# A change to a kernel

A Trainium2 kernel in raw Bass for eight cores. Each change is traced through the code before it is run; then its result is given, and at the end why.

## The inputs

From the reference program:

~~~python
kernel_name = 'mk_flamingo_gated_d1_seqx_r8_f29c62'
~~~

The reference program's inputs, by name, type and shape, before any split over the cores:

~~~text
x: float32 [16, 128, 128]
ctx_1024: float32 [16, 77, 128]
g_xattn: float32 [1]
g_ffn: float32 [1]
L0_xattn_Wq: float32 [128, 128]
L0_xattn_Wkv: float32 [128, 256]
L0_xattn_Wproj: float32 [128, 128]
L0_xattn_q_gamma: float32 [8]
L0_xattn_k_gamma: float32 [8]
L0_ffn_Wg: float32 [128, 8]
L0_ffn_bg: float32 [8]
L0_ffn_W1: float32 [8, 128, 512]
L0_ffn_b1: float32 [8, 512]
L0_ffn_W3: float32 [8, 128, 512]
L0_ffn_b3: float32 [8, 512]
L0_ffn_W2: float32 [8, 512, 128]
L0_ffn_b2: float32 [8, 128]
~~~

## The kernel

This version passes the check below. Parts that the changes do not touch are left out, as marked.

~~~python
import numpy as np
import concourse.bass as bass
from concourse import mybir
from concourse.alu_op_type import AluOpType as ALU
from contextlib import ExitStack
CORES = 8
BATCHES = 16
NB = BATCHES // CORES
P = 128
D = 128
T = NB * P
HEADS = 16
HD = D // HEADS
KEYS = 77
KP = KEYS + 1
FF = 512
EXPERTS = 8
FB = FF // P
UNITS = EXPERTS * FB
EW = 3 * FF
SLOT = 32
ROWG = P // SLOT
BLK = HEADS // ROWG
VPITCH = SLOT + HD
NK = NB * KEYS
LN_EPS, RMS_EPS, TOP_EPS = 1e-5, 1e-6, 1e-6
PAIRS = UNITS // 2
EP = FB // 2
LAG = 3
FFB = 4
NCH = 2
A_COLS = dict(wkv=2 * D, ctxT=NB * KP, wq=D, xT=T)
B_COLS = dict(gq=HD, gk=HD, bg=EXPERTS, iota=EXPERTS, sel_e=EXPERTS, wg=EXPERTS, b1=UNITS, b3=UNITS, b2=D,
              wp=D)
def places(cols):
    at, start = {}, 0
    for name, width in cols.items():
        at[name] = slice(start, start + width)
        start += width
    return at, start
A_AT, A_W = places(A_COLS)
B_AT, B_W = places(B_COLS)
XT_AT, WP_AT = A_AT["xT"].start, B_AT["wp"].start
ON_VECTOR = (1, 2)
EARLY = 3
WARM = dict(start=12, norm=8, ln=3, var=2, x2=6)
FIRST_STEPS, STEPS = 5, 3
ADDED = (6, 7, 9, 11, 13)
def piece(k):
    return slice(k * FF, (k + 1) * FF)
def build(nc, in_a, in_b, in_g, in_w, out):
    f32, f32r, u32 = mybir.dt.float32, mybir.dt.float32r, mybir.dt.uint32
    ACT, AX = mybir.ActivationFunctionType, mybir.AxisListType
    with ExitStack() as stack:
        def sb(name, shape, dt=f32):
            return stack.enter_context(nc.sbuf_tensor(name, shape, dt))
        def sem(name):
            return stack.enter_context(nc.semaphore(name))
# ... lines 59 to 64 left out
        wp = wp_sb[:, :]
        b1, b3 = (b_sb[:, B_AT[n]] for n in ("b1", "b3"))
        b2_twice = b_sb[0:2 * EXPERTS, B_AT["b2"]]
        sel_e_raw = b_sb[0:2 * EXPERTS, B_AT["sel_e"]]
        gates = sb("gates", [P, 2])
        w_raw = sb("w_raw", [P, EXPERTS, EW])
        w_hi, w_lo = sb("w_hi", [P, EXPERTS, 2 * FF], f32r), sb("w_lo", [P, EXPERTS, 2 * FF], f32r)
        sel_e = sb("sel_e", [2 * EXPERTS, EXPERTS], f32r)
        ident_sb = sb("ident_sb", [P, P])
        ident = ident_sb[:, :]
# ... lines 75 to 80 left out
        wc, pad = sb("wc", [P, D]), sb("pad", [P, 1])
        bias_q, bias_k = sb("bias_q", [P, 1]), sb("bias_k", [P, 1])
        ksq, kln, ky, kt, kg, kn = (sb(n, [P, NK]) for n in ("ksq", "kln", "ky", "kt", "kg", "kn"))
        xsq, qsq, qln, qy, qt, qg, qS = (
            sb(n, [P, NB, P]) for n in ("xsq", "qsq", "qln", "qy", "qt", "qg", "qS"))
        kbd = sb("kbd", [P, NB, BLK, KEYS])
        m_t, mS = sb("m_t", [P, NB, P]), sb("mS", [P, NB, P], f32r)
        va, ones = sb("va", [KEYS, NB, ROWG, BLK * VPITCH]), sb("ones", [KEYS, BLK * VPITCH])
        probs = sb("probs", [KEYS, NB, ROWG, BLK * P])
        rden, oT = sb("rden", [P, NB, P]), sb("oT", [P, NB, P])
        wpg, wpc, wsum, wmean = sb("wpg", [P, D]), sb("wpc", [P, D]), sb("wsum", [P, 1]), sb("wmean", [P, 1])
        csq, xn = sb("csq", [P, NB, D + 1]), sb("xn", [P, NB, D])
        eps_root, neg_half = sb("eps_root", [P, 1]), sb("neg_half", [P, 1])
        csum, rx = sb("csum", [P, NB]), sb("rx", [P, NB])
        x2 = sb("x2", [P, NB, P])
        x2h, x2l = sb("x2h", [P, T], f32r), sb("x2l", [P, T], f32r)
# ... lines 97 to 99 left out
        e12, cw = sb("e12", [P, NB, 2, EXPERTS]), sb("cw", [P, NB, EXPERTS])
        c_st = sb("c_st", [P, NB, 2 * EXPERTS], f32r)
        cT = sb("cT", [2 * EXPERTS, T], f32r)
        cbc = sb("cbc", [P, EXPERTS // 2, 2 * T])
        hf = sb("hf", [P, FFB, 2 * T])
        yt, acc = sb("yt", [P, 2, T]), sb("acc", [P, T])
        bank = [stack.enter_context(nc.psum_tensor(f"bank{i}", [P, 512], f32)) for i in range(8)]
        cm_ps, xc_ps, q_ps, k_ps = bank[0][:, 0:D], bank[7][:, 0:T], [bank[1][:, 0:P], bank[2][:, 0:P]], bank[3][:, 0:NK]
        msq_ps, msk_ps, v_ps = [bank[4][:, 0:P], bank[5][:, 0:P]], bank[6][:, 0:NK], bank[0][0:KEYS, 0:T]
# ... lines 109 to 111 left out
        o_ps = [bank[1][:, 0:P], bank[4][:, 0:P]]
        den_ps = [bank[1][:, P:2 * P], bank[2][:, 0:P]]
        c_eps, c_ps = [bank[7][:, 0:D + 1], bank[5][:, 0:D + 1]], [bank[7][:, 0:D], bank[5][:, 0:D]]
        x2T_ps = [bank[1][:, 0:P], bank[3][:, 0:P]]
        x1_ps = bank[6][:, 0:T]
        lg_ps = bank[2][:, 0:NB * EXPERTS]
        cT_ps, base_ps = bank[3][0:2 * EXPERTS, 0:T], bank[3][:, 0:T]
# ... lines 119 to 122 left out
        y_ps = [bank[6 + e % 2][:, 0:T] for e in range(EXPERTS - 1)] + [up[PAIRS - 3][:, 0:T]]
        a_in, xT_in, b_in, wp_in, g_in, out_done = (
            sem(n) for n in ("a_in", "xT_in", "b_in", "wp_in", "g_in", "out_done"))
        w_in = [sem(f"w_in{e}") for e in range(EXPERTS)]
        hi_done = [sem(f"hi_done{e}") for e in range(EXPERTS)]
        lo_done = [sem(f"lo_done{e}") for e in range(EXPERTS)]
        init, one_done, id_done, half_done, mt_init, pool_init, center_done, head_done, row_done, pick_done, sel_done, tanh_done = (
            sem(n) for n in ("init", "one_done", "id_done", "half_done", "mt_init", "pool_init", "center_done", "head_done", "row_done", "pick_done", "sel_done",
                             "tanh_done"))
        dve_step = sem("dve_step")
# ... lines 133 to 136 left out
        kln_done, ky_done, kt_done, kg_done, ku_done, kn_done, kbd_done = (
            sem(n) for n in ("kln_done", "ky_done", "kt_done", "kg_done", "ku_done", "kn_done", "kbd_done"))
# ... lines 139 to 146 left out
        wpg_done, wpc_done = sem("wpg_done"), sem("wpc_done")
        c_full, csum_done, rx_done, xn_done, x2T_full, x1_full, x1_done, x2_done = (
            sem(n) for n in ("c_full", "csum_done", "rx_done", "xn_done", "x2T_full", "x1_full", "x1_done", "x2_done"))
        x2h_done, x2l_done, lg_full, lg_done, ex_done, route_step = (
            sem(n) for n in ("x2h_done", "x2l_done", "lg_full", "lg_done", "ex_done", "route_step"))
        cT_full, cT_done, base_full = (sem(n) for n in ("cT_full", "cT_done", "base_full"))
        up_full, gate_full, silu_done, h_done, down_done = (
            sem(n) for n in ("up_full", "gate_full", "silu_done", "h_done", "down_done"))
        cbc_full, cbc_done, y_read, acc_done, out_ready = (
            sem(n) for n in ("cbc_full", "cbc_done", "y_read", "acc_done", "out_ready"))
        ROUTED = 14
        block = stack.enter_context(nc.Block())
        def nth(b, j):
            return b * ROWG + j
        def rows(r):
            return slice(SLOT * r, SLOT * (r + 1))
        def half(h):
            return slice(2 * SLOT * h, 2 * SLOT * (h + 1))
        def cols(i):
            return slice(P * i, P * (i + 1))
        def before(t):
            return t - 3 if t in (3, 4) else t - 2
        @block.sync
        def _(sp):
            sp.dma_start(a_sb[:, 0:XT_AT], in_a[:, 0:XT_AT]).then_inc(a_in, 16)
            sp.dma_start(a_sb[:, XT_AT:A_W], in_a[:, XT_AT:A_W]).then_inc(xT_in, 16)
            sp.dma_start(b_sb[:, :], in_b[:, 0:WP_AT]).then_inc(b_in, 16)
            for i in range(BLK):
                sp.dma_start(wp_sb[rows(i), :], in_b[:, WP_AT:B_W].rearrange("(r i d) c -> i r d c", r=ROWG, i=BLK)[i]
                             ).then_inc(wp_in, 16)
            for e in range(EXPERTS):
                sp.dma_start(w_raw[:, e, :], in_w[e, :, :]).then_inc(w_in[e], 16)
            sp.wait_ge(out_ready, NB)
            sp.dma_start(out, acc[:, :]).then_inc(out_done, 16)
            sp.wait_ge(out_done, 16)
        @block.gpsimd
        def _(pool):
            def split_lo(e, k):
                pool.wait_ge(hi_done[e], k + 1)
                s = piece(k)
                nc.gpsimd.tensor_tensor(w_lo[:, e, s], w_raw[:, e, s], w_hi[:, e, s].bitcast(f32),
                                        ALU.subtract).then_inc(lo_done[e], 1)
            nc.gpsimd.memset(ident, 1.0).then_inc(one_done, 1)
            pool.wait_ge(one_done, 1)
            nc.gpsimd.affine_select(ident, ident, [[-1, P]], ALU.is_equal, 0.0, base=0, channel_multiplier=1).then_inc(id_done, 1)
            nc.gpsimd.memset(neg_half[:, :], -0.5).then_inc(half_done, 1)
            nc.gpsimd.memset(m_t[:, :, :], 0.0).then_inc(mt_init, 1)
            nc.gpsimd.memset(va[:, :, :, :], 0.0).then_inc(pool_init, 1)
            nc.gpsimd.memset(ones[:, :], 0.0).then_inc(pool_init, 1)
            pool.wait_ge(pool_init, 2)
            nc.gpsimd.memset(ones[:, :].rearrange("p (i s) -> p i s", i=BLK)[:, :, 0:HD], 1.0).then_inc(pool_init, 1)
            pool.wait_ge(ky_done, 1)
            nc.gpsimd.tensor_tensor(kt[:, :], ky[:, :], ky[:, :], ALU.mult).then_inc(kt_done, 1)
            for b in range(NB):
                pool.wait_ge(qy_done, b + 1)
                nc.gpsimd.tensor_tensor(qt[:, b, :], qy[:, b, :], qy[:, b, :], ALU.mult).then_inc(qt_done, 1)
            pool.wait_ge(kn_done, 1)
            pool.wait_ge(row_done, 1)
            nc.gpsimd.tensor_tensor(kbd[:, 1, :, :], kn[:, KEYS:NK].unsqueeze(1).to_broadcast([P, BLK, KEYS]),
                                    of_row[:, :].unsqueeze(2).to_broadcast([P, BLK, KEYS]), ALU.mult).then_inc(kbd1_done, 1)
            for k in range(NCH):
                split_lo(0, k)
            pool.wait_ge(hi_done[2], NCH)
            for k in range(NCH):
                split_lo(1, k)
            pool.wait_ge(half_done, 1)
            for b in range(NB):
                pool.wait_ge(csum_done, b + 1)
                nc.gpsimd.tensor_tensor(rx[:, b:b + 1], csum[:, b:b + 1], neg_half[:, :], ALU.pow).then_inc(rx_done, 1)
            pool.wait_ge(x2l_done, NB)
            for e in range(2, EXPERTS):
                for k in range(NCH):
                    split_lo(e, k)
        @block.scalar
        def _(act):
            act.dma_start(gates[:, :], in_g).then_inc(g_in, 16)
            nc.scalar.preload_act_table_set("exp_and_others")
            act.wait_ge(g_in, 16)
            nc.scalar.activation(gates[:, :], gates[:, :], ACT.Tanh).then_inc(tanh_done, 1)
            nc.scalar.preload_act_table_set("natural_log_exp_and_others")
            def split_hi(e, k):
                act.wait_ge(w_in[e], 16)
                s = piece(k)
                nc.scalar.copy(w_hi[:, e, s], w_raw[:, e, s]).then_inc(hi_done[e], 1)
            act.wait_ge(k_full, 1)
            nc.scalar.activation(ksq[:, :], k_ps, ACT.Square).then_inc(ksq_done, 1)
            act.wait_ge(xc_full, 1)
            nc.scalar.activation(xsq[:, :, :].rearrange("p b t -> p (b t)"), xc_ps, ACT.Square).then_inc(xsq_done, 1)
            for b in range(NB):
                act.wait_ge(q_full, b + 1)
                nc.scalar.activation(qsq[:, b, :], q_ps[b], ACT.Square).then_inc(qsq_done, 1)
            act.wait_ge(init, 3)
            act.wait_ge(msk_full, 1)
            nc.scalar.activation(kln[:, :], msk_ps, ACT.Ln, bias=bias_k[:, 0:1]).then_inc(kln_done, 1)
# ... lines 241 to 250 left out
            act.wait_ge(pool_init, 1)
            act.wait_ge(v_full, 1)
            for b in range(NB):
                nc.scalar.copy(va[:, b, :, :].rearrange("p i (r s) -> p r i s", r=ROWG)[:, :, :, 0:HD],
                               v_ps[:, cols(b)].rearrange("p (r i d) -> p r i d", r=ROWG, i=BLK)).then_inc(v_done, 1)
            act.wait_ge(b_in, 16)
            nc.scalar.copy(sel_e[:, :], sel_e_raw).then_inc(sel_done, 1)
            for k in range(NCH):
                split_hi(0, k)
            def prob(b, r):
                act.wait_ge(score_full, nth(b, r) + 1)
                nc.scalar.activation(probs[:, b, r, :], score[b][r][0:KEYS, :], ACT.Exp).then_inc(probs_done, 1)
            def max_rows(h):
                act.wait_ge(mT_full, h + 1)
                nc.scalar.copy(mS[half(h), 0, :], mT_ps[0][half(h), :]).then_inc(mS_done, 1)
            max_rows(0)
            prob(0, 0)
# ... lines 268 to 270 left out
            for r in range(ROWG):
                prob(1, r)
            def square(b):
                act.wait_ge(c_full, b + 1)
                nc.scalar.activation(csq[:, b, :], c_eps[b], ACT.Square, accum_out=csum[:, b:b + 1]).then_inc(csum_done, 1)
            def x2_high(b):
                act.wait_ge(x2T_full, b + 1)
                nc.scalar.copy(x2h[:, cols(b)], x2T_ps[b]).then_inc(x2h_done, 1)
            square(0)
            x2_high(0)
            square(1)
            x2_high(1)
            act.wait_ge(lg_done, 1)
            nc.scalar.activation(ex[:, :, :], lg[:, :, :], ACT.Exp).then_inc(ex_done, 1)
            nc.scalar.preload_act_table_set("silu_and_others")
            def silu(t):
                act.wait_ge(up_full, t + 1)
                if t >= FFB:
                    act.wait_ge(down_done, t - FFB + 1)
                for k in range(2):
                    nc.scalar.activation(hf[:, t % FFB, k * T:(k + 1) * T], up[t][:, k * T:(k + 1) * T], ACT.Silu,
                                         bias=b1[:, 2 * t + k:2 * t + k + 1]).then_inc(silu_done, 1)
            def broadcast(g):
                act.wait_ge(cbc_full, g + 1)
                nc.scalar.copy(cbc[:, g, :], cbc_ps[g % 2][:, :]).then_inc(cbc_done, 1)
            late = [(e, k) for e in range(EARLY, EXPERTS) for k in range(NCH)]
            for t in range(PAIRS):
                silu(t)
                if t == 4:
                    act.wait_ge(cT_full, 1)
                    nc.scalar.copy(cT[:, :], cT_ps).then_inc(cT_done, 1)
                if 5 <= t < 5 + EXPERTS // 2:
                    broadcast(t - 5)
                if late:
                    split_hi(*late.pop(0))
        @block.vector
        def _(dve):
            ve = nc.vector
            steps = [0]
            def link(ins):
                steps[0] += 1
                ins.then_inc(dve_step, 1)
                dve.wait_ge(dve_step, steps[0])
            def hold():
                return ve.memset(pad[:, :], 0.0)
# ... lines 316 to 333 left out
            dve.wait_ge(cm_full, 1)
            ve.tensor_tensor(wc[:, :], wq, cm_ps, ALU.subtract).then_inc(wc_done, 1)
            dve.wait_ge(b_in, 16)
            link(ve.scalar_tensor_tensor(out=gam[:, :], in0=gk, scalar=-0.5 * float(HD) ** -0.5, in1=gq,
                                         op0=ALU.mult, op1=ALU.mult))
            link(ve.tensor_tensor(gam[:, :], gam[:, :], of_dim[:, :], ALU.mult))
            link(ve.tensor_reduce(gcol[:, :], gam[:, :], AX.X, ALU.add))
            def scale_q(b):
                dve.wait_ge(qy_done, b + 1)
                ve.scalar_tensor_tensor(out=qg[:, b, :], in0=q_ps[b], scalar=-0.5, in1=qy[:, b, :],
                                        op0=ALU.mult, op1=ALU.mult).then_inc(qg_done, 1)
            def refine_q(b):
                dve.wait_ge(qt_done, b + 1)
                ve.scalar_tensor_tensor(out=msq_ps[b], in0=msq_ps[b], scalar=RMS_EPS * LN_EPS, in1=qt[:, b, :],
                                        op0=ALU.add, op1=ALU.mult).then_inc(qu_done, 1)
                dve.wait_ge(qg_done, b + 1)
                dve.wait_ge(qu_done, b + 1)
                ve.scalar_tensor_tensor(out=qS[:, b, :], in0=msq_ps[b], scalar=-3.0, in1=qg[:, b, :],
                                        op0=ALU.add, op1=ALU.mult).then_inc(qS_done, 1)
            dve.wait_ge(ky_done, 1)
            ve.scalar_tensor_tensor(out=kg[:, :], in0=k_ps, scalar=gcol[:, 0:1], in1=ky[:, :],
                                    op0=ALU.mult, op1=ALU.mult).then_inc(kg_done, 1)
            scale_q(0)
            dve.wait_ge(kt_done, 1)
            ve.scalar_tensor_tensor(out=msk_ps, in0=msk_ps, scalar=RMS_EPS, in1=kt[:, :],
                                    op0=ALU.add, op1=ALU.mult).then_inc(ku_done, 1)
            dve.wait_ge(kg_done, 1)
            dve.wait_ge(ku_done, 1)
            ve.scalar_tensor_tensor(out=kn[:, :], in0=msk_ps, scalar=-3.0, in1=kg[:, :],
                                    op0=ALU.add, op1=ALU.mult).then_inc(kn_done, 1)
            refine_q(0)
            dve.wait_ge(kn_done, 1)
            ve.tensor_tensor(kbd[:, 0, :, :], kn[:, 0:KEYS].unsqueeze(1).to_broadcast([P, BLK, KEYS]),
                             of_row[:, :].unsqueeze(2).to_broadcast([P, BLK, KEYS]), ALU.mult).then_inc(kbd_done, 1)
            scale_q(1)
            refine_q(1)
            dve.wait_ge(mt_init, 1)
            def largest(b, r):
                dve.wait_ge(max_full[b], r + 1)
                ve.tensor_reduce(m_t[:, b, SLOT * r:SLOT * r + BLK],
                                 max_ps[b][r][:, 0:BLK * KEYS].rearrange("p (i t) -> p i t", i=BLK),
                                 AX.X, ALU.max, negate=True).then_inc(max_done[b], 1)
            largest(0, 0)
            largest(0, 1)
# ... lines 378 to 384 left out
            def divide(b):
                dve.wait_ge(den_full, b + 1)
                if b == 0:
                    dve.wait_ge(o_full, 1)
                ve.reciprocal(rden[:, b, :], den_ps[b]).then_inc(rden_done, 1)
                dve.wait_ge(rden_done, b + 1)
                dve.wait_ge(o_full, b + 1)
                ve.tensor_tensor(oT[:, b, :], o_ps[b], rden[:, b, :], ALU.mult).then_inc(oT_done, 1)
            def hi(e):
                dve.wait_ge(w_in[e], 16)
                for k in range(NCH):
                    ve.tensor_copy(w_hi[:, e, piece(k)], w_raw[:, e, piece(k)]).then_inc(hi_done[e], 1)
            hi(1)
            dve.wait_ge(tanh_done, 1)
            dve.wait_ge(wp_in, 16 * BLK)
            ve.tensor_scalar(wpg[:, :], wp, gates[:, 0:1], None, ALU.mult).then_inc(wpg_done, 1)
            dve.wait_ge(wpg_done, 1)
            link(ve.tensor_reduce(wsum[:, :], wpg[:, :], AX.X, ALU.add))
            link(ve.tensor_scalar(wmean[:, :], wsum[:, :], 1.0 / D, None, ALU.mult))
            ve.tensor_scalar(wpc[:, :], wpg[:, :], wmean[:, 0:1], None, ALU.subtract).then_inc(wpc_done, 1)
            divide(0)
            hi(2)
            divide(1)
            def normed(b):
                dve.wait_ge(rx_done, b + 1)
                ve.tensor_scalar(xn[:, b, :], c_ps[b], rx[:, b:b + 1], float(D) ** 0.5, ALU.mult, ALU.mult).then_inc(xn_done, 1)
            def x2_copy(b):
                dve.wait_ge(x2h_done, b + 1)
                ve.tensor_copy(x2[:, b, :], x2T_ps[b]).then_inc(x2_done, 1)
            def x2_low(b):
                dve.wait_ge(x2h_done, b + 1)
                ve.tensor_tensor(x2l[:, cols(b)], x2T_ps[b], x2h[:, cols(b)].bitcast(f32),
                                 ALU.subtract).then_inc(x2l_done, 1)
            normed(0)
            x2_low(0)
            x2_copy(0)
            normed(1)
            x2_low(1)
            x2_copy(1)
            dve.wait_ge(lg_full, NB)
            link(ve.tensor_tensor(lg[:, :, :], lg_ps.rearrange("p (b e) -> p b e", b=NB),
                                  bg.unsqueeze(1).to_broadcast([P, NB, EXPERTS]), ALU.add))
            link(ve.tensor_reduce(r4[:, :], lg[:, :, :], AX.X, ALU.max))
            ve.tensor_tensor(lg[:, :, :], lg[:, :, :], r4[:, :].unsqueeze(2).to_broadcast([P, NB, EXPERTS]),
                             ALU.subtract).then_inc(lg_done, 1)
            dve.wait_ge(x1_full, 1)
            ve.tensor_copy(acc[:, :], x1_ps).then_inc(x1_done, 1)
            routed = [0]
            def route(ins):
                routed[0] += 1
                ins.then_inc(route_step, 1)
            def wide(ap, n):
                return ap.unsqueeze(2).to_broadcast([P, NB, n])
            def each_batch(op):
                hold()
                for b in range(NB):
                    ins = op(b)
                return ins
            def after_exp():
                dve.wait_ge(ex_done, 1)
                return ve.tensor_reduce(s4[:, :], ex[:, :, :], AX.X, ALU.add)
# ... lines 446 to 468 left out
            def router_steps(n):
                for _ in range(min(n, len(router))):
                    if routed[0]:
                        dve.wait_ge(route_step, routed[0])
                    route(router.pop(0)())
            def hidden(t):
                dve.wait_ge(gate_full, t + 1)
                for k in range(2):
                    dve.wait_ge(silu_done, 2 * t + k + 1)
                    s = slice(k * T, (k + 1) * T)
                    ve.scalar_tensor_tensor(out=hf[:, t % FFB, s], in0=gate[t][:, s],
                                            scalar=b3[:, 2 * t + k:2 * t + k + 1], in1=hf[:, t % FFB, s],
                                            op0=ALU.add, op1=ALU.mult).then_inc(h_done, 1)
                router_steps(STEPS)
            def weigh_last():
                dve.wait_ge(down_done, PAIRS)
                dve.wait_ge(acc_done, EXPERTS - 1)
                last, halves = (EXPERTS - 1) % 2, [cols(b) for b in range(NB)]
                for s in halves:
                    ve.tensor_tensor(yt[:, last, s], y_ps[-1][:, s], cbc[:, EXPERTS // 2 - 1, T:2 * T][:, s],
                                     ALU.mult).then_inc(y_read, 1)
                dve.wait_ge(acc_done, EXPERTS)
                for b, s in enumerate(halves):
                    dve.wait_ge(y_read, EXPERTS + b)
                    ve.tensor_tensor(acc[:, s], acc[:, s], yt[:, last, s], ALU.add).then_inc(out_ready, 1)
            def weigh(e):
                dve.wait_ge(down_done, EP * (e + 1))
                dve.wait_ge(cbc_done, e // 2 + 1)
                if e >= 2:
                    dve.wait_ge(acc_done, e)
                ve.tensor_tensor(yt[:, e % 2, :], y_ps[e], cbc[:, e // 2, e % 2 * T:(e % 2 + 1) * T],
                                 ALU.mult).then_inc(y_read, 1)
            def add(e):
                dve.wait_ge(y_read, e + 1)
                dve.wait_ge(acc_done, e + 1)
                ve.tensor_tensor(acc[:, :], acc[:, :], yt[:, e % 2, :], ALU.add).then_inc(acc_done, 1)
            router_steps(FIRST_STEPS)
            for t in range(PAIRS):
                hidden(t)
                if t == 5:
                    dve.wait_ge(base_full, 1)
                    dve.wait_ge(x1_done, 1)
                    ve.tensor_tensor(acc[:, :], base_ps, acc[:, :], ALU.add).then_inc(acc_done, 1)
                if t in ADDED:
                    weigh(ADDED.index(t))
                    add(ADDED.index(t))
            weigh(EXPERTS - 3)
            add(EXPERTS - 3)
            weigh(EXPERTS - 2)
            add(EXPERTS - 2)
            weigh_last()
        @block.tensor
        def _(pe):
            def three(dst, a_hi, a_lo, b_hi, b_lo, start=True, stop=True):
                nc.tensor.matmul(dst, a_hi, b_hi, start=start, stop=False)
                nc.tensor.matmul(dst, a_lo, b_hi, start=False, stop=False)
                return nc.tensor.matmul(dst, a_hi, b_lo, start=False, stop=stop)
            def mm(dst, a, b, start=True, stop=True, **more):
                return nc.tensor.matmul(dst, a, b, start=start, stop=stop, **more)
            def warm(n, into):
                for _ in range(n):
                    nc.tensor.matmul(into[:, 0:2 * P], filler[:, 0:P], filler[:, :], start=True, stop=True)
# ... lines 531 to 553 left out
            def largest(b, r):
                mm(max_ps[b][r][:, 0:BLK * KEYS], qS[rows(r), b, :],
                   kbd[rows(r), b, :, :].rearrange("p i t -> p (i t)")).then_inc(max_full[b], 1)
            def turn_half(h):
                seen = slice(0, 2 * SLOT * (h + 1))
                nc.tensor.transpose(mT_ps[0][seen, :], m_t[:, 0, seen], ident).then_inc(mT_full, 1)
            def scores(b, groups):
                for i in range(BLK):
                    for r in groups:
                        mm(score[b][r][0:KEYS, cols(i)], kbd[rows(r), b, i, :], qS[rows(r), b, :],
                           start=(i == 0), stop=False, skip_group_check=True)
            def less_max(b, groups):
                for i in range(BLK):
                    for r in groups:
                        ins = mm(score[b][r][0:KEYS, cols(i)],
                                 pick[rows(r), i:i + 1].to_broadcast([SLOT, KEYS]), mS[rows(r), b, :],
                                 start=False, stop=True, skip_group_check=True)
                        if i == BLK - 1:
                            ins.then_inc(score_full, 1)
            def weighted(b, r):
                for i in range(BLK):
                    ins = mm(o_ps[b][rows(i), :], va[:, b, i, rows(r)], probs[:, b, r, cols(i)],
                             start=(r == 0), stop=(r == ROWG - 1), skip_group_check=True)
                if r == ROWG - 1:
                    ins.then_inc(o_full, 1)
# ... lines 579 to 584 left out
            def centered(b):
                mm(c_ps[b], xT[:, cols(b)], center[:, :], stop=False, skip_group_check=True)
                mm(c_eps[b][:, D:D + 1], mean_w[:, :], eps_root[:, :], start=False, skip_group_check=True)
                pe.wait_ge(oT_done, b + 1)
                pe.wait_ge(wpc_done, 1)
                mm(c_ps[b], oT[:, b, :], wpc[:, :], start=False, skip_group_check=True).then_inc(c_full, 1)
            def turn_x2(b):
                pe.wait_ge(xn_done, b + 1)
                nc.tensor.transpose(x2T_ps[b], xn[:, b, :], ident).then_inc(x2T_full, 1)
            def logits(b):
                pe.wait_ge(x2_done, b + 1)
                mm(lg_ps[:, b * EXPERTS:(b + 1) * EXPERTS], x2[:, b, :], wg).then_inc(lg_full, 1)
# ... lines 597 to 604 left out
            pe.wait_ge(v_done, NB)
            pe.wait_ge(max_done[0], 2)
            turn_half(0)
            largest(1, 1)
            largest(1, 2)
            pe.wait_ge(max_done[1], 1)
            largest(1, 3)
            pe.wait_ge(pick_done, 1)
            pe.wait_ge(mS_done, 1)
            less_max(0, (0, 1))
            pe.wait_ge(max_done[0], ROWG)
            turn_half(1)
            scores(0, (2, 3))
# ... lines 618 to 637 left out
            centered(0)
            pe.wait_ge(wpg_done, 1)
            mm(x1_ps, ident, xT, stop=False)
            mm(x1_ps[:, cols(0)], wpg[:, :], oT[:, 0, :], start=False, stop=False)
            warm(WARM["ln"], bank[0])
            turn_x2(0)
            warm(WARM["var"], bank[0])
            centered(1)
            mm(x1_ps[:, cols(1)], wpg[:, :], oT[:, 1, :], start=False).then_inc(x1_full, 1)
            warm(WARM["x2"], bank[0])
            turn_x2(1)
            pe.wait_ge(x2h_done, NB)
            pe.wait_ge(x2l_done, NB)
            def up_gate(t):
                e = t // EP
                if t % EP == 0:
                    pe.wait_ge(hi_done[e], NCH)
                    pe.wait_ge(lo_done[e], NCH)
                for m, (dst, full) in enumerate(((up[t], up_full), (gate[t], gate_full))):
                    if t == PAIRS - 1:
                        pe.wait_ge(cbc_done, EXPERTS // 2)
                    elif t > 2:
                        pe.wait_ge(h_done if m else silu_done, 2 * before(t) + 2)
                    for k in range(2):
                        c = m * FF + (2 * (t % EP) + k) * P
                        ins = three(dst[:, k * T:(k + 1) * T], w_hi[:, e, c:c + P], w_lo[:, e, c:c + P],
                                    x2h[:, :], x2l[:, :])
                    ins.then_inc(full, 1)
            def down(t):
                e = t // EP
                if t == 0:
                    pe.wait_ge(x1_done, 1)
                if t % EP == 0 and e == EXPERTS - 1:
                    pe.wait_ge(silu_done, 2 * (PAIRS - 3) + 2)
                elif t % EP == 0 and e >= 2:
                    pe.wait_ge(y_read, e - 1)
                for k in range(2):
                    pe.wait_ge(h_done, 2 * t + k + 1)
                    f = 2 * (t % EP) + k
                    c = 2 * FF + f * P
                    ins = mm(y_ps[e], w_raw[:, e, c:c + P], hf[:, t % FFB, k * T:(k + 1) * T],
                             start=(f == 0), stop=(f == FB - 1))
                ins.then_inc(down_done, 1)
            def weights(g):
                for k in range(2):
                    ins = mm(cbc_ps[g % 2][:, k * T:(k + 1) * T],
                             sel_e[:, 2 * g + k:2 * g + k + 1].to_broadcast([2 * EXPERTS, P]), cT[:, :])
                ins.then_inc(cbc_full, 1)
            up_gate(0)
            logits(0)
# ... lines 688 to 713 left out
_PROGRAM = {}
def program():
    if "nc" not in _PROGRAM:
# ... lines 717 to 719 left out
        args = [nc.dram_tensor(n, s, f32, kind="ExternalInput").ap() for n, s in shapes.items()]
        out = nc.dram_tensor("out_T", (D, T), f32, kind="ExternalOutput").ap()
# ... lines 722 to 728 left out
    def rows(a, n=P):
        return np.repeat(np.asarray(a).reshape(1, -1), n, axis=0)
    def tall(a):
        a = np.asarray(a)
        return np.concatenate([a, np.zeros((P - a.shape[0], a.shape[1]), np.float32)], axis=0)
    def blocks(a):
        return np.asarray(a).reshape(UNITS, P).T
    def turned(a):
        return a.transpose(2, 0, 1).reshape(D, -1)
# ... lines 738 to 759 left out
~~~

## The check

Each version is built for the chip and then run in the instruction-level simulator with its race detector on. The run must end, and the outputs must be finite and agree with the reference within bounds. A version can fail by a data race, a semaphore race, a deadlock, NaN or inf, wrong values, a read of memory that it has not written, or a refusal by the build. The simulator fills memory that was never written with NaN and refuses most reads of bytes that still belong to an earlier tile.

## Change 1, to the kernel above

~~~diff
--- before.py
+++ after.py
@@ -28,7 +28,7 @@
 EP = FB // 2
 LAG = 3
 FFB = 4
-NCH = 2
+NCH = 3
 A_COLS = dict(wkv=2 * D, ctxT=NB * KP, wq=D, xT=T)
 B_COLS = dict(gq=HD, gk=HD, bg=EXPERTS, iota=EXPERTS, sel_e=EXPERTS, wg=EXPERTS, b1=UNITS, b3=UNITS, b2=D,
               wp=D)
@@ -41,9 +41,12 @@
 A_AT, A_W = places(A_COLS)
 B_AT, B_W = places(B_COLS)
 XT_AT, WP_AT = A_AT["xT"].start, B_AT["wp"].start
-ON_VECTOR = (1, 2)
-EARLY = 3
-WARM = dict(start=12, norm=8, ln=3, var=2, x2=6)
+LATE = 4
+POOL_FIRST = [(2, 2), (3, 0), (3, 1), (3, 2)]
+POOL_LO = {2: (4, 0), 3: (4, 1), 4: (5, 0), 5: (5, 1), 6: (6, 0), 7: (6, 1), 8: (7, 0), 9: (7, 1)}
+VECTOR_LO = {6: (4, 2), 8: (5, 2), 10: (6, 2), 12: (7, 2)}
+HB, LEAD, TAIL = 4, 2, 2
+WARM = dict(start=12, norm=18, on=3, sq=5, xn=5, x2=3)
 FIRST_STEPS, STEPS = 5, 3
 ADDED = (6, 7, 9, 11, 13)
 def piece(k):
@@ -68,7 +71,7 @@
         sel_e_raw = b_sb[0:2 * EXPERTS, B_AT["sel_e"]]
         gates = sb("gates", [P, 2])
         w_raw = sb("w_raw", [P, EXPERTS, EW])
-        w_hi, w_lo = sb("w_hi", [P, EXPERTS, 2 * FF], f32r), sb("w_lo", [P, EXPERTS, 2 * FF], f32r)
+        w_hi, w_lo = sb("w_hi", [P, EXPERTS - 1, EW], f32r), sb("w_lo", [P, EXPERTS - 1, EW], f32r)
         sel_e = sb("sel_e", [2 * EXPERTS, EXPERTS], f32r)
         ident_sb = sb("ident_sb", [P, P])
         ident = ident_sb[:, :]
@@ -81,12 +84,14 @@
         wc, pad = sb("wc", [P, D]), sb("pad", [P, 1])
         bias_q, bias_k = sb("bias_q", [P, 1]), sb("bias_k", [P, 1])
         ksq, kln, ky, kt, kg, kn = (sb(n, [P, NK]) for n in ("ksq", "kln", "ky", "kt", "kg", "kn"))
-        xsq, qsq, qln, qy, qt, qg, qS = (
-            sb(n, [P, NB, P]) for n in ("xsq", "qsq", "qln", "qy", "qt", "qg", "qS"))
+        early = sb("early", [P, 3, NB, P])
+        xsq, qsq, qln = (early[:, i, :, :] for i in range(3))
+        qy, qt, qg, qS = (sb(n, [P, NB, P]) for n in ("qy", "qt", "qg", "qS"))
         kbd = sb("kbd", [P, NB, BLK, KEYS])
         m_t, mS = sb("m_t", [P, NB, P]), sb("mS", [P, NB, P], f32r)
         va, ones = sb("va", [KEYS, NB, ROWG, BLK * VPITCH]), sb("ones", [KEYS, BLK * VPITCH])
-        probs = sb("probs", [KEYS, NB, ROWG, BLK * P])
+        wide = sb("wide", [P, NB * ROWG, BLK * P])
+        probs = wide[0:KEYS, :, :].rearrange("p (b r) t -> p b r t", b=NB)
         rden, oT = sb("rden", [P, NB, P]), sb("oT", [P, NB, P])
         wpg, wpc, wsum, wmean = sb("wpg", [P, D]), sb("wpc", [P, D]), sb("wsum", [P, 1]), sb("wmean", [P, 1])
         csq, xn = sb("csq", [P, NB, D + 1]), sb("xn", [P, NB, D])
@@ -100,9 +105,9 @@
         e12, cw = sb("e12", [P, NB, 2, EXPERTS]), sb("cw", [P, NB, EXPERTS])
         c_st = sb("c_st", [P, NB, 2 * EXPERTS], f32r)
         cT = sb("cT", [2 * EXPERTS, T], f32r)
-        cbc = sb("cbc", [P, EXPERTS // 2, 2 * T])
-        hf = sb("hf", [P, FFB, 2 * T])
-        yt, acc = sb("yt", [P, 2, T]), sb("acc", [P, T])
+        cbc, hf = wide[:, 0:EXPERTS // 2, :], wide[:, EXPERTS // 2:EXPERTS // 2 + FFB, :]
+        hh, hl = sb("hh", [P, HB, 2 * T], f32r), sb("hl", [P, HB, 2 * T], f32r)
+        yt, acc = early[:, 0:2, :, :].rearrange("p e b t -> p e (b t)"), early[:, 2, :, :].rearrange("p b t -> p (b t)")
         bank = [stack.enter_context(nc.psum_tensor(f"bank{i}", [P, 512], f32)) for i in range(8)]
         cm_ps, xc_ps, q_ps, k_ps = bank[0][:, 0:D], bank[7][:, 0:T], [bank[1][:, 0:P], bank[2][:, 0:P]], bank[3][:, 0:NK]
         msq_ps, msk_ps, v_ps = [bank[4][:, 0:P], bank[5][:, 0:P]], bank[6][:, 0:NK], bank[0][0:KEYS, 0:T]
@@ -126,6 +131,7 @@
         w_in = [sem(f"w_in{e}") for e in range(EXPERTS)]
         hi_done = [sem(f"hi_done{e}") for e in range(EXPERTS)]
         lo_done = [sem(f"lo_done{e}") for e in range(EXPERTS)]
+        last_lo_done = sem("last_lo_done")
         init, one_done, id_done, half_done, mt_init, pool_init, center_done, head_done, row_done, pick_done, sel_done, tanh_done = (
             sem(n) for n in ("init", "one_done", "id_done", "half_done", "mt_init", "pool_init", "center_done", "head_done", "row_done", "pick_done", "sel_done",
                              "tanh_done"))
@@ -150,8 +156,8 @@
         x2h_done, x2l_done, lg_full, lg_done, ex_done, route_step = (
             sem(n) for n in ("x2h_done", "x2l_done", "lg_full", "lg_done", "ex_done", "route_step"))
         cT_full, cT_done, base_full = (sem(n) for n in ("cT_full", "cT_done", "base_full"))
-        up_full, gate_full, silu_done, h_done, down_done = (
-            sem(n) for n in ("up_full", "gate_full", "silu_done", "h_done", "down_done"))
+        up_full, gate_full, silu_done, h_done, hh_done, hl_done, hl_tail, down_done = (
+            sem(n) for n in ("up_full", "gate_full", "silu_done", "h_done", "hh_done", "hl_done", "hl_tail", "down_done"))
         cbc_full, cbc_done, y_read, acc_done, out_ready = (
             sem(n) for n in ("cbc_full", "cbc_done", "y_read", "acc_done", "out_ready"))
         ROUTED = 14
@@ -164,6 +170,8 @@
             return slice(2 * SLOT * h, 2 * SLOT * (h + 1))
         def cols(i):
             return slice(P * i, P * (i + 1))
+        def by_unit(t):
+            return t < EP + LEAD or t >= PAIRS - LEAD
         def before(t):
             return t - 3 if t in (3, 4) else t - 2
         @block.sync
@@ -184,7 +192,7 @@
             def split_lo(e, k):
                 pool.wait_ge(hi_done[e], k + 1)
                 s = piece(k)
-                nc.gpsimd.tensor_tensor(w_lo[:, e, s], w_raw[:, e, s], w_hi[:, e, s].bitcast(f32),
+                nc.gpsimd.tensor_tensor(w_lo[:, e - 1, s], w_raw[:, e, s], w_hi[:, e - 1, s].bitcast(f32),
                                         ALU.subtract).then_inc(lo_done[e], 1)
             nc.gpsimd.memset(ident, 1.0).then_inc(one_done, 1)
             pool.wait_ge(one_done, 1)
@@ -200,23 +208,32 @@
             for b in range(NB):
                 pool.wait_ge(qy_done, b + 1)
                 nc.gpsimd.tensor_tensor(qt[:, b, :], qy[:, b, :], qy[:, b, :], ALU.mult).then_inc(qt_done, 1)
-            pool.wait_ge(kn_done, 1)
-            pool.wait_ge(row_done, 1)
+            pool.wait_ge(kbd_done, 1)
             nc.gpsimd.tensor_tensor(kbd[:, 1, :, :], kn[:, KEYS:NK].unsqueeze(1).to_broadcast([P, BLK, KEYS]),
                                     of_row[:, :].unsqueeze(2).to_broadcast([P, BLK, KEYS]), ALU.mult).then_inc(kbd1_done, 1)
             for k in range(NCH):
-                split_lo(0, k)
+                split_lo(1, k)
             pool.wait_ge(hi_done[2], NCH)
-            for k in range(NCH):
-                split_lo(1, k)
+            for k in range(2):
+                split_lo(2, k)
             pool.wait_ge(half_done, 1)
             for b in range(NB):
                 pool.wait_ge(csum_done, b + 1)
                 nc.gpsimd.tensor_tensor(rx[:, b:b + 1], csum[:, b:b + 1], neg_half[:, :], ALU.pow).then_inc(rx_done, 1)
             pool.wait_ge(x2l_done, NB)
-            for e in range(2, EXPERTS):
-                for k in range(NCH):
-                    split_lo(e, k)
+            for e, k in POOL_FIRST:
+                split_lo(e, k)
+            for t in range(EP, PAIRS):
+                if t >= HB + EP:
+                    pool.wait_ge(down_done, t - HB + 1)
+                units = 1 if by_unit(t) else 2
+                for k in range(0, 2 if t < PAIRS - TAIL else 1, units):
+                    pool.wait_ge(hh_done, 2 * (t - EP) + k + units)
+                    s = slice(k * T, (k + units) * T)
+                    nc.gpsimd.tensor_tensor(hl[:, t % HB, s], hf[:, t % FFB, s], hh[:, t % HB, s].bitcast(f32),
+                                            ALU.subtract).then_inc(hl_done, units)
+                if t in POOL_LO:
+                    split_lo(*POOL_LO[t])
         @block.scalar
         def _(act):
             act.dma_start(gates[:, :], in_g).then_inc(g_in, 16)
@@ -227,7 +244,7 @@
             def split_hi(e, k):
                 act.wait_ge(w_in[e], 16)
                 s = piece(k)
-                nc.scalar.copy(w_hi[:, e, s], w_raw[:, e, s]).then_inc(hi_done[e], 1)
+                nc.scalar.copy(w_hi[:, e - 1, s], w_raw[:, e, s]).then_inc(hi_done[e], 1)
             act.wait_ge(k_full, 1)
             nc.scalar.activation(ksq[:, :], k_ps, ACT.Square).then_inc(ksq_done, 1)
             act.wait_ge(xc_full, 1)
@@ -256,7 +273,7 @@
             act.wait_ge(b_in, 16)
             nc.scalar.copy(sel_e[:, :], sel_e_raw).then_inc(sel_done, 1)
             for k in range(NCH):
-                split_hi(0, k)
+                split_hi(1, k)
             def prob(b, r):
                 act.wait_ge(score_full, nth(b, r) + 1)
                 nc.scalar.activation(probs[:, b, r, :], score[b][r][0:KEYS, :], ACT.Exp).then_inc(probs_done, 1)
@@ -274,28 +291,43 @@
                 act.wait_ge(c_full, b + 1)
                 nc.scalar.activation(csq[:, b, :], c_eps[b], ACT.Square, accum_out=csum[:, b:b + 1]).then_inc(csum_done, 1)
             def x2_high(b):
-                act.wait_ge(x2T_full, b + 1)
-                nc.scalar.copy(x2h[:, cols(b)], x2T_ps[b]).then_inc(x2h_done, 1)
+                act.wait_ge(x2_done, b + 1)
+                nc.scalar.copy(x2h[:, cols(b)], x2[:, b, :]).then_inc(x2h_done, 1)
             square(0)
+            split_hi(3, 0)
+            square(1)
             x2_high(0)
-            square(1)
+            split_hi(3, 1)
             x2_high(1)
+            split_hi(3, 2)
             act.wait_ge(lg_done, 1)
             nc.scalar.activation(ex[:, :, :], lg[:, :, :], ACT.Exp).then_inc(ex_done, 1)
             nc.scalar.preload_act_table_set("silu_and_others")
             def silu(t):
                 act.wait_ge(up_full, t + 1)
-                if t >= FFB:
+                if FFB <= t < FFB + EP:
                     act.wait_ge(down_done, t - FFB + 1)
+                elif t >= FFB:
+                    act.wait_ge(hl_done, 2 * (t - FFB - EP) + 2)
                 for k in range(2):
                     nc.scalar.activation(hf[:, t % FFB, k * T:(k + 1) * T], up[t][:, k * T:(k + 1) * T], ACT.Silu,
                                          bias=b1[:, 2 * t + k:2 * t + k + 1]).then_inc(silu_done, 1)
+            def high(t):
+                if t >= HB + EP:
+                    act.wait_ge(down_done, t - HB + 1)
+                units = 1 if by_unit(t) else 2
+                for k in range(0, 2, units):
+                    act.wait_ge(h_done, 2 * t + k + units)
+                    s = slice(k * T, (k + units) * T)
+                    nc.scalar.copy(hh[:, t % HB, s], hf[:, t % FFB, s]).then_inc(hh_done, units)
             def broadcast(g):
                 act.wait_ge(cbc_full, g + 1)
                 nc.scalar.copy(cbc[:, g, :], cbc_ps[g % 2][:, :]).then_inc(cbc_done, 1)
-            late = [(e, k) for e in range(EARLY, EXPERTS) for k in range(NCH)]
+            late = [(e, k) for e in range(LATE, EXPERTS) for k in range(NCH)]
             for t in range(PAIRS):
                 silu(t)
+                if t > EP:
+                    high(t - 1)
                 if t == 4:
                     act.wait_ge(cT_full, 1)
                     nc.scalar.copy(cT[:, :], cT_ps).then_inc(cT_done, 1)
@@ -303,6 +335,7 @@
                     broadcast(t - 5)
                 if late:
                     split_hi(*late.pop(0))
+            high(PAIRS - 1)
         @block.vector
         def _(dve):
             ve = nc.vector
@@ -338,6 +371,13 @@
                                          op0=ALU.mult, op1=ALU.mult))
             link(ve.tensor_tensor(gam[:, :], gam[:, :], of_dim[:, :], ALU.mult))
             link(ve.tensor_reduce(gcol[:, :], gam[:, :], AX.X, ALU.add))
+            dve.wait_ge(tanh_done, 1)
+            dve.wait_ge(wp_in, 16 * BLK)
+            ve.tensor_scalar(wpg[:, :], wp, gates[:, 0:1], None, ALU.mult).then_inc(wpg_done, 1)
+            dve.wait_ge(wpg_done, 1)
+            link(ve.tensor_reduce(wsum[:, :], wpg[:, :], AX.X, ALU.add))
+            link(ve.tensor_scalar(wmean[:, :], wsum[:, :], 1.0 / D, None, ALU.mult))
+            ve.tensor_scalar(wpc[:, :], wpg[:, :], wmean[:, 0:1], None, ALU.subtract).then_inc(wpc_done, 1)
             def scale_q(b):
                 dve.wait_ge(qy_done, b + 1)
                 ve.scalar_tensor_tensor(out=qg[:, b, :], in0=q_ps[b], scalar=-0.5, in1=qy[:, b, :],
@@ -346,6 +386,7 @@
                 dve.wait_ge(qt_done, b + 1)
                 ve.scalar_tensor_tensor(out=msq_ps[b], in0=msq_ps[b], scalar=RMS_EPS * LN_EPS, in1=qt[:, b, :],
                                         op0=ALU.add, op1=ALU.mult).then_inc(qu_done, 1)
+            def finish_q(b):
                 dve.wait_ge(qg_done, b + 1)
                 dve.wait_ge(qu_done, b + 1)
                 ve.scalar_tensor_tensor(out=qS[:, b, :], in0=msq_ps[b], scalar=-3.0, in1=qg[:, b, :],
@@ -357,16 +398,18 @@
             dve.wait_ge(kt_done, 1)
             ve.scalar_tensor_tensor(out=msk_ps, in0=msk_ps, scalar=RMS_EPS, in1=kt[:, :],
                                     op0=ALU.add, op1=ALU.mult).then_inc(ku_done, 1)
+            refine_q(0)
             dve.wait_ge(kg_done, 1)
             dve.wait_ge(ku_done, 1)
             ve.scalar_tensor_tensor(out=kn[:, :], in0=msk_ps, scalar=-3.0, in1=kg[:, :],
                                     op0=ALU.add, op1=ALU.mult).then_inc(kn_done, 1)
-            refine_q(0)
+            finish_q(0)
             dve.wait_ge(kn_done, 1)
             ve.tensor_tensor(kbd[:, 0, :, :], kn[:, 0:KEYS].unsqueeze(1).to_broadcast([P, BLK, KEYS]),
                              of_row[:, :].unsqueeze(2).to_broadcast([P, BLK, KEYS]), ALU.mult).then_inc(kbd_done, 1)
             scale_q(1)
             refine_q(1)
+            finish_q(1)
             dve.wait_ge(mt_init, 1)
             def largest(b, r):
                 dve.wait_ge(max_full[b], r + 1)
@@ -393,34 +436,26 @@
             def hi(e):
                 dve.wait_ge(w_in[e], 16)
                 for k in range(NCH):
-                    ve.tensor_copy(w_hi[:, e, piece(k)], w_raw[:, e, piece(k)]).then_inc(hi_done[e], 1)
-            hi(1)
-            dve.wait_ge(tanh_done, 1)
-            dve.wait_ge(wp_in, 16 * BLK)
-            ve.tensor_scalar(wpg[:, :], wp, gates[:, 0:1], None, ALU.mult).then_inc(wpg_done, 1)
-            dve.wait_ge(wpg_done, 1)
-            link(ve.tensor_reduce(wsum[:, :], wpg[:, :], AX.X, ALU.add))
-            link(ve.tensor_scalar(wmean[:, :], wsum[:, :], 1.0 / D, None, ALU.mult))
-            ve.tensor_scalar(wpc[:, :], wpg[:, :], wmean[:, 0:1], None, ALU.subtract).then_inc(wpc_done, 1)
+                    ve.tensor_copy(w_hi[:, e - 1, piece(k)], w_raw[:, e, piece(k)]).then_inc(hi_done[e], 1)
+            hi(2)
             divide(0)
-            hi(2)
             divide(1)
             def normed(b):
                 dve.wait_ge(rx_done, b + 1)
                 ve.tensor_scalar(xn[:, b, :], c_ps[b], rx[:, b:b + 1], float(D) ** 0.5, ALU.mult, ALU.mult).then_inc(xn_done, 1)
             def x2_copy(b):
-                dve.wait_ge(x2h_done, b + 1)
+                dve.wait_ge(x2T_full, b + 1)
                 ve.tensor_copy(x2[:, b, :], x2T_ps[b]).then_inc(x2_done, 1)
             def x2_low(b):
                 dve.wait_ge(x2h_done, b + 1)
                 ve.tensor_tensor(x2l[:, cols(b)], x2T_ps[b], x2h[:, cols(b)].bitcast(f32),
                                  ALU.subtract).then_inc(x2l_done, 1)
             normed(0)
-            x2_low(0)
             x2_copy(0)
             normed(1)
+            x2_copy(1)
+            x2_low(0)
             x2_low(1)
-            x2_copy(1)
             dve.wait_ge(lg_full, NB)
             link(ve.tensor_tensor(lg[:, :, :], lg_ps.rearrange("p (b e) -> p b e", b=NB),
                                   bg.unsqueeze(1).to_broadcast([P, NB, EXPERTS]), ALU.add))
@@ -480,6 +515,17 @@
                                             scalar=b3[:, 2 * t + k:2 * t + k + 1], in1=hf[:, t % FFB, s],
                                             op0=ALU.add, op1=ALU.mult).then_inc(h_done, 1)
                 router_steps(STEPS)
+            def low(t):
+                dve.wait_ge(down_done, t - HB + 1)
+                dve.wait_ge(hh_done, 2 * (t - EP) + 2)
+                s = slice(T, 2 * T)
+                ve.tensor_tensor(hl[:, t % HB, s], hf[:, t % FFB, s], hh[:, t % HB, s].bitcast(f32),
+                                 ALU.subtract).then_inc(hl_tail, 1)
+            def split_lo(e, k):
+                dve.wait_ge(hi_done[e], k + 1)
+                s = piece(k)
+                ve.tensor_tensor(w_lo[:, e - 1, s], w_raw[:, e, s], w_hi[:, e - 1, s].bitcast(f32),
+                                 ALU.subtract).then_inc(last_lo_done, 1)
             def weigh_last():
                 dve.wait_ge(down_done, PAIRS)
                 dve.wait_ge(acc_done, EXPERTS - 1)
@@ -512,7 +558,11 @@
                 if t in ADDED:
                     weigh(ADDED.index(t))
                     add(ADDED.index(t))
+                if t in VECTOR_LO:
+                    split_lo(*VECTOR_LO[t])
+            low(PAIRS - 2)
             weigh(EXPERTS - 3)
+            low(PAIRS - 1)
             add(EXPERTS - 3)
             weigh(EXPERTS - 2)
             add(EXPERTS - 2)
@@ -605,10 +655,9 @@
             pe.wait_ge(v_done, NB)
             pe.wait_ge(max_done[0], 2)
             turn_half(0)
-            largest(1, 1)
-            largest(1, 2)
             pe.wait_ge(max_done[1], 1)
-            largest(1, 3)
+            for r in range(1, ROWG):
+                largest(1, r)
             pe.wait_ge(pick_done, 1)
             pe.wait_ge(mS_done, 1)
             less_max(0, (0, 1))
@@ -639,20 +688,25 @@
             pe.wait_ge(wpg_done, 1)
             mm(x1_ps, ident, xT, stop=False)
             mm(x1_ps[:, cols(0)], wpg[:, :], oT[:, 0, :], start=False, stop=False)
-            warm(WARM["ln"], bank[0])
-            turn_x2(0)
-            warm(WARM["var"], bank[0])
+            warm(WARM["on"], bank[0])
             centered(1)
             mm(x1_ps[:, cols(1)], wpg[:, :], oT[:, 1, :], start=False).then_inc(x1_full, 1)
+            warm(WARM["sq"], bank[0])
+            turn_x2(0)
+            warm(WARM["xn"], bank[0])
+            turn_x2(1)
             warm(WARM["x2"], bank[0])
-            turn_x2(1)
-            pe.wait_ge(x2h_done, NB)
-            pe.wait_ge(x2l_done, NB)
+            pe.wait_ge(x2_done, NB)
             def up_gate(t):
                 e = t // EP
-                if t % EP == 0:
-                    pe.wait_ge(hi_done[e], NCH)
-                    pe.wait_ge(lo_done[e], NCH)
+                if t == 0:
+                    pe.wait_ge(w_in[0], 16)
+                elif t == EP:
+                    pe.wait_ge(x2h_done, NB)
+                    pe.wait_ge(x2l_done, NB)
+                if t % EP == 0 and e:
+                    pe.wait_ge(hi_done[e], 2)
+                    pe.wait_ge(lo_done[e], 2)
                 for m, (dst, full) in enumerate(((up[t], up_full), (gate[t], gate_full))):
                     if t == PAIRS - 1:
                         pe.wait_ge(cbc_done, EXPERTS // 2)
@@ -660,23 +714,43 @@
                         pe.wait_ge(h_done if m else silu_done, 2 * before(t) + 2)
                     for k in range(2):
                         c = m * FF + (2 * (t % EP) + k) * P
-                        ins = three(dst[:, k * T:(k + 1) * T], w_hi[:, e, c:c + P], w_lo[:, e, c:c + P],
-                                    x2h[:, :], x2l[:, :])
+                        if e == 0:
+                            ins = mm(dst[:, k * T:(k + 1) * T], w_raw[:, 0, c:c + P],
+                                     x2[:, :, :].rearrange("p b t -> p (b t)"))
+                        else:
+                            ins = three(dst[:, k * T:(k + 1) * T], w_hi[:, e - 1, c:c + P], w_lo[:, e - 1, c:c + P],
+                                        x2h[:, :], x2l[:, :])
                     ins.then_inc(full, 1)
             def down(t):
                 e = t // EP
                 if t == 0:
                     pe.wait_ge(x1_done, 1)
+                if t % EP == 0 and e:
+                    pe.wait_ge(hi_done[e], NCH)
+                    if e < LATE:
+                        pe.wait_ge(lo_done[e], NCH)
+                    else:
+                        pe.wait_ge(last_lo_done, e - LATE + 1)
                 if t % EP == 0 and e == EXPERTS - 1:
                     pe.wait_ge(silu_done, 2 * (PAIRS - 3) + 2)
                 elif t % EP == 0 and e >= 2:
                     pe.wait_ge(y_read, e - 1)
                 for k in range(2):
-                    pe.wait_ge(h_done, 2 * t + k + 1)
                     f = 2 * (t % EP) + k
-                    c = 2 * FF + f * P
-                    ins = mm(y_ps[e], w_raw[:, e, c:c + P], hf[:, t % FFB, k * T:(k + 1) * T],
-                             start=(f == 0), stop=(f == FB - 1))
+                    c, s = 2 * FF + f * P, slice(k * T, (k + 1) * T)
+                    if e == 0:
+                        pe.wait_ge(h_done, 2 * t + k + 1)
+                        ins = mm(y_ps[0], w_raw[:, 0, c:c + P], hf[:, t % FFB, s], start=(f == 0), stop=(f == FB - 1))
+                        continue
+                    tail = t - (PAIRS - TAIL)
+                    if tail < 0:
+                        pe.wait_ge(hl_done, 2 * (t - EP) + (k + 1 if by_unit(t) else 2))
+                    elif k == 0:
+                        pe.wait_ge(hl_done, 2 * (PAIRS - TAIL - EP) + tail + 1)
+                    else:
+                        pe.wait_ge(hl_tail, tail + 1)
+                    ins = three(y_ps[e], w_hi[:, e - 1, c:c + P], w_lo[:, e - 1, c:c + P],
+                                hh[:, t % HB, s], hl[:, t % HB, s], start=(f == 0), stop=(f == FB - 1))
                 ins.then_inc(down_done, 1)
             def weights(g):
                 for k in range(2):
~~~

### Trace

1. Hunks in order.
- Constants: `NCH` 2 to 3, `LATE`, `POOL_FIRST`, `POOL_LO`, `VECTOR_LO`, `HB`, `LEAD`, `TAIL`.
- `w_hi`, `w_lo` become [P, 7, 1536], index `e - 1`.
- `early` holds xsq/qsq/qln and later yt/acc. `wide` holds probs and later cbc/hf. `hh`, `hl` are new.
- Semaphores `last_lo_done`, `hh_done`, `hl_done`, `hl_tail`.
- Pool: lo splits regrouped, hl loop. ACT: `x2_high` reads SBUF, `high(t)`, earlier `split_hi(3, k)`.
- DVE: wpg/wpc moved up, `refine_q` split, x2 copies before x2 lows, `low`, `split_lo`.
- PE: largest order, warm-ups, expert 0 in plain fp32, down by `three`.

2. Space. The two weight tensors grow from 65536 to 86016 bytes per partition. hh and hl add 16384. Folding cbc and hf into wide saves 16384, and yt and acc into early saves 3072. Net growth is 17408. The large printed tensors (w_raw 49152, weights 86016, wide 16384, hh/hl 16384, and the rest) come to about 200000 against about 208 KiB usable under the Trainium skill's SBUF page. Lines 59 to 64, 75 to 80 and 97 to 99 are left out, so the total cannot be closed exactly; the printed part leaves about 13000 bytes.

3. Names. Does `def wide(ap, n)` in the vector block break the tensor `wide`? It is local to that function, while probs, cbc and hf were bound outside. It closes.

4. Can wide be overwritten while probs are live? hf is slots 4..7, the probs of b=1; cbc is slots 0..3. silu(0) waits `up_full` 1, incremented by a matmul after every `weighted` in PE order. The Trainium skill states that matmuls complete in program order. cbc waits `cbc_full`, later still. Partitions 77..127 of hf are first written by silu. It closes.

5. early: acc lies on qln, whose reader produces qy; DVE waited `qy_done` for both batches in `scale_q`. yt lies on xsq and qsq, read by PE; weigh(0) waits `down_done` 2, far later on PE. It closes.

6. hf reuse. At t=4 and 5 silu waits down(0) and down(1), the fp32 readers. At t=6 it waits `hl_done` 2, so Pool has read slot 2. At t=15 it waits 20, which is hl(11). high(t-4) is ordered before hl by `hh_done`. Slots of t=14 and 15 are not written again.

7. hh and hl counts. high(2), high(3) add 1+1 each; high(4)..high(13) add 2 at once; high(14), high(15) add 1+1. Pool's wait at t=4 is 2·2+0+2=6, matching 2+2+2. Pool gives 24 for t=2..13, then one each for 14 and 15, so 25 and 26. PE's tail wait is 24+tail+1, that is 25 and 26; the second units come through `hl_tail` 1 and 2 from low(14) and low(15). An increment of 2 on a compute instruction is new; the Trainium skill's summary says compute semaphores go by 1, but shows no refusal of 2. A small risk stays.

8. hh/hl slot reuse at t=6: high, Pool and later `low` wait `down_done` t-3, which covers down(t-4), the slot's last reader. For low(15) this is down(11). It closes.

9. Weight pieces. ACT makes e=4 at t=0..2, e=5 at 3..5, e=6 at 6..8, e=7 at 9..11. Pool's (7,0) follows hl(8) and needs ACT's trip 9; that trip needs hl(5), so no cycle. (7,1) needs trip 10, which needs hl(6). DVE's third pieces come after t=6, 8, 10, 12; `last_lo_done` reads 1..4 for down(8), (10), (12), (14). Experts 1 to 3 use `lo_done` 3, from Pool's first splits and POOL_FIRST. up_gate needs only pieces 0 and 1, produced first by one engine each.

10. Is there a cycle through the tail? high(t-1) needs hidden(t-1) and down(t-5). weigh(4) at t=13 needs down(9), which needs hl(9). low(14) needs down(10). weigh(5) needs down(11), weigh(6) down(13), and both lows stand ahead of weigh(6). The main PE loop is left out, but with `LAG = 3` none of these waits looks forward.

11. The x2 chain: rx gives normed(0), PE turns, DVE copies, `x2_done`, ACT rounds, `x2h_done`, DVE lows. split_hi(3, k) between them waits only on a DMA. turn_x2(0) now follows centered(1), whose oT comes from divide(1), already before normed. No cycle.

12. The sharp question: PE passes `pe.wait_ge(x2_done, NB)` while x2_low(0) and x2_low(1) may still read `x2T_ps`, banks 1 and 3. The wait on `x2l_done` now stands at `t == EP`, trip 2. If up or gate of trips 0 and 1 lay in bank 1 or 3, PE's write and DVE's read would be unordered. Their assignment is in lines 119 to 122, left out, and neither `before(t)` nor the y banks fixes it alone. `before(4) = 1` shows trip 2's pair is not what trip 4 waits for, so a pair set apart for trip 2 is consistent with banks 1 and 3, and so are other layouts. lg in bank 2 and x1 in bank 6 do not meet it. Banks 5 and 7 are closed, as normed(1) precedes x2_copy(1).

13. The front. Pool's `kbd_done` wait covers kn and of_row, since the incrementing op read both. wpg moved up keeps its tanh, wp_in and wpg_done waits. refine_q(0) needs qt_done 1, from Pool after qy_done 1, already needed by scale_q(0). `largest(1, 1)` waits `max_done[1]` 1, which needs only largest(1,0); that issue is left out.

14. Values: expert 0 is fp32 by fp32 with x2; others use hi/lo products for down too, so precision is kept. Operands are SBUF for Pool throughout. In the printed lines the counts, aliases and waits close. The riskiest access is the early up_gate(0) beside x2_low's PSUM read, whose only printed closing line is the `x2l_done` wait at trip 2. The forecast is a pass, with a data race on bank 1 or 3 as the chief alternative.

Verdict before the run: it passes the check (chance of passing: 62 in 100).

### Result

The version failed with a data race.

~~~text
PsumBankConflict: PSUM bank conflict (core 0): PE WRITE(bank1) and the earlier DVE READ(bank1) both use PSUM bank 1, partitions 0-31, and nothing orders them: the earlier instruction is DVE instruction #51 and engine PE is only synchronized with DVE instructions through #50.
Prior Instruction I-484 : DVE TensorTensor out=[dt.float32r@x2l_set:[[256, 128], [1, 128]]] in=[dt.float32@bank1_set:[[512, 128], [1, 128]], dt.float32@x2h_set:[[256, 128], [1, 128]]] op=AluOpType.subtract  update:S[x2l_done]++1
Current Instruction I-940 :  PE Matmult out=[dt.float32@bank1_set:[[512, 128], [1, 256]]] in=[dt.float32@x2_set:[[256, 128], [1, 256]], dt.float32@w_raw_set+256:[[12288, 128], [1, 128]]] start_tensor_calc=True stop_tensor_calc=True tile_size=(128, 128) tile_position=(0, 0) 
~~~

## Trying a fix

Step 12 found it. PE write I-940 reads `w_raw` column 256, so it is `up[1]` in bank 1; DVE #51, I-484, is `x2_low(0)`, and `x2_done` covers only #50. Taking `x2_low`'s operand from SBUF keeps the early start and frees bank 3 too.

~~~diff
--- before.py
+++ after.py
@@ -449,5 +449,5 @@
             def x2_low(b):
                 dve.wait_ge(x2h_done, b + 1)
-                ve.tensor_tensor(x2l[:, cols(b)], x2T_ps[b], x2h[:, cols(b)].bitcast(f32),
+                ve.tensor_tensor(x2l[:, cols(b)], x2[:, b, :], x2h[:, cols(b)].bitcast(f32),
                                  ALU.subtract).then_inc(x2l_done, 1)
             normed(0)
~~~

`x2` holds the same fp32 values, and ACT's `x2h_done` follows its wait on `x2_done`, so DVE's read comes after its own copy. The last DVE reads of `x2T_ps` are then the copies that PE waits for. PE and DVE only read `x2` together. No count or space changes. A second fault in the long expert loop, hidden by the early stop, remains the chief risk. Chance of passing: 82 in 100.

The patched version passed the check.

The run confirms the ordering in the simulator, not on a chip, where the patched version was not run. The patch cures the fault: `x2_low` has no PSUM operand left, and no wait was added, so the early start of expert 0 stays. It gives up only PSUM as the source: both inputs now come from SBUF, while Pool waits for `x2l_done`. The same line mends both batches; no other place needs it.

## Why change 1 failed

The Trainium skill's PSUM page gives the rule: a TensorE write and a VectorE read on one bank and quadrant need ordering, or the chip may raise `PSUM_COLLISION` and the read may return wrong data. Before the change, `pe.wait_ge(x2l_done, NB)` ahead of every `up_gate` supplied it. Trip 0's matmuls delay the write, but nothing orders it. Harm on a chip is possible; not run.

The trace in hindsight. Step 12 asked the right question, then let it go: "a pair set apart for trip 2 is consistent with banks 1 and 3". It did not weigh the printed users of those banks.

`cT_ps` and `base_ps` sit in bank 3 and are read by ACT at `t == 4` and DVE at `t == 5`, while `before(3)` = 0, `before(4)` = 1 and `before(5)` = 3 keep the pairs of trips 0 and 1 in rotation. `y_ps` takes banks 6 and 7 for all experts but the last. Each `up` or `gate` trip fills 2T = 512 fp32, a whole bank, so the two early pairs need four banks, and bank 1 was a likely one. The left-out lines keep this short of proof.

That open point was reason enough to trust no layout. Step 14 then named the `x2l_done` wait at trip 2 as a closing line, though it cannot cover trips 0 and 1. The patched version needs no layout for `x2_low`, since its reads of banks 1 and 3 are gone.

To carry over. When a wait on another engine's PSUM access is moved later, check the bank and quadrants of each PSUM access that now comes before it against every access that the remaining waits do not order. Where the bank layout is not in view, the waits and lifetimes that fix the rotation narrow it down.
